# A change to a kernel

A Trainium2 kernel in raw Bass. Each change is traced through the code before it is run; then its result is given, and at the end why.

## The inputs

From the reference program:

~~~python
kernel_name = 'mk_gnn_resnorm_d2_gnn_r8_830ef0'
~~~

The reference program's inputs, by name, type and shape:

~~~text
x: float32 [6250, 64]
src: int32 [200000]
dst: int32 [200000]
edge_type_5: int32 [200000]
edge_weight: float32 [200000]
edge_weight_n2: float32 [200000]
L0_gnn_W0: float32 [5, 64, 64]
L0_gnn_Al0: float32 [5, 64, 64]
L0_gnn_Ar0: float32 [5, 64, 64]
L0_gnn_W1: float32 [5, 64, 64]
L0_gnn_Al1: float32 [5, 64, 64]
L0_gnn_Ar1: float32 [5, 64, 64]
L0_gnn_Wres: float32 [64, 64]
L0_gnn_bres: float32 [64]
L1_gnn_W: float32 [64, 64]
L1_gnn_b: float32 [64]
L1_gnn_deg_coeff: float32 [2]
L1_gnn_coeff_param: float32 [3]
L1_gnn_scale_param: float32 [1]
~~~

## The kernel

This version passes the check below. Parts that the changes do not touch are left out, as marked.

~~~python
from contextlib import ExitStack, contextmanager
import concourse.bass as bass
from concourse import mybir
F32 = mybir.dt.float32
I32 = mybir.dt.int32
ALU = mybir.AluOpType
ACT = mybir.ActivationFunctionType
AX = mybir.AxisListType
DVE, POOL, SP = mybir.EngineType.DVE, mybir.EngineType.Pool, mybir.EngineType.SP
P = 128
F = 64
T = 5
# ... lines 13 to 18 left out
NT = -(-NODES // P)
NPAD = NT * P
# ... lines 21 to 31 left out
STRIP = P
TWIN = 8
GROUPS = ROWS // 2
NGPAD = NPAD + P
# ... lines 36 to 39 left out
SB = 448
NSB = NPAD // SB
PAIRS = GROUPS // 2
# ... lines 43 to 45 left out
CH = 7
# ... lines 47 to 51 left out
def take(eng, sem, n=1):
    eng.wait_ge(sem, n).then_inc(sem, -n)
def build(nc, A, out):
    ctx = ExitStack()
    with ctx:
        scopes = []
        def sem(name, keep=False):
            if keep or not scopes:
                return ctx.enter_context(nc.semaphore(name))
            s = nc.alloc_semaphore(name)
            scopes[-1].append(s)
            return s
# ... lines 64 to 77 left out
        def sb(name, shape, dt=F32, c=ctx):
            return c.enter_context(nc.sbuf_tensor(name, shape, dt))
# ... lines 80 to 86 left out
        x_sb = sb("x_sb", [P, NT, F])
        sums_t = sb("sums_t", [P, NPAD + WIN])
        feat = sums_t[0:F, :]
        skip = sb("skip", [P, NT, F])
# ... lines 91 to 97 left out
        coeff = sb("coeff", [P, 8])
# ... lines 99 to 111 left out
        def chunks(eng, ahead, work):
            ahead(0, 0)
            with eng.Fori(0, NCH // 2) as i:
# ... lines 115 to 120 left out
        with scope() as s1, nc.Block() as block:
# ... lines 122 to 124 left out
            z, lg = (buf.ap().rearrange("p i f -> p (i f)")[:, 0:ROWLEN] for buf in (acc, skip))
            first = sb("first", [P, 2], I32, s1)
# ... lines 127 to 131 left out
            al, ar, wt = ([buf.ap().rearrange("p i f -> p (i f)")[0:F, ROWLEN + k * T * F:ROWLEN + (k + 1) * T * F].rearrange("k (t n) -> k t n", t=T) for k in ks]
                          for buf, ks in ((acc, (0, 1)), (acc, (2, 3)), (skip, (0, 1))))
# ... lines 134 to 150 left out
            def _(sp):
                sp.wait_ge(s_pad, 6)
                sp.dma_start(x_sb[:, 0:NT - 1, :], A["x"][0:(NT - 1) * P, :].rearrange("(i p) f -> p i f", p=P)).then_inc(s_x, 16)
                sp.dma_start(x_sb[0:LAST, NT - 1, :], A["x"][(NT - 1) * P:NODES, :]).then_inc(s_x, 16)
# ... lines 155 to 159 left out
                sp.dma_start(first[0:ROWS - 2, 1:2], A["dst"][0:full].rearrange("(g n) -> g n", n=2 * ROWLEN)[:, 0:1]
                             .rearrange("g (a o) -> g a o", a=1).to_broadcast([GROUPS - 1, 2, 1])).then_inc(s_first, 16)
                sp.dma_start(first[ROWS - 2:ROWS, 1:2], A["dst"][full:full + 1].partition_broadcast(2)).then_inc(s_first, 16)
                sp.wait_ge(s_off, 1)
                sp.dma_start(offs_d.ap(), off_i[0:ROWS, :]).then_inc(s_offd, 16)
                sp.dma_start(firsts_d.ap(), first[0:ROWS, :]).then_inc(s_offd, 16)
# ... lines 166 to 191 left out
            def _(act):
# ... lines 193 to 204 left out
                for l in range(2):
                    act.wait_ge(s_wt, l + 1)
                    act.activation(wt[l][:, :, :], ps_w[l][0:F, 0:T * F].rearrange("k (t n) -> k t n", t=T), ACT.Copy).then_inc(s_wtc, 1)
# ... lines 208 to 212 left out
                def copy(i, q):
                    act.activation(xs[q][:, :].rearrange("p (c f) -> p c f", f=F), x_sb[:, bass.ds(i * CH, CH), :], ACT.Copy).then_inc(s_xs, 1)
                def keep(i, q):
                    take(act, s_xturned)
                    for k, m in ((0, 4), (1, CH - 4)):
                        last = act.activation(feat[:, bass.ds(i * (CH * P) + k * 4 * P, m * P)], ps_turn[q][0:F, k * 512:k * 512 + m * P], ACT.Copy)
# ... lines 219 to 227 left out
                for q in range(2):
                    act.sem_inc(s_turn_free[q], 1)
                with act.Fori(0, JT // 2) as i:
                    for q in range(2):
                        take(act, s_turn_free[q])
                        act.activation(turn[0:ROWS, q, :, :], row[0:ROWS, :, bass.ds(i * (2 * P) + q * P, P)], ACT.Copy).then_inc(s_turn_in[q], 1)
            @block.vector
            def _(dve):
# ... lines 236 to 241 left out
                dve.memset(x_sb[:, NT - 1, :], 0.0).then_inc(s_pad, 1)
# ... lines 243 to 250 left out
                for l in range(2):
                    link(dve.tensor_tensor(al[l][:, :, :], al[l][:, :, :], ar[l][:, :, :], ALU.add))
                link(dve.tensor_reduce(asum[0][:, :, :], al[0].rearrange("k t (h d) -> k t h d", h=HEADS), AX.X, ALU.add))
                dve.tensor_reduce(asum[1][:, :], al[1][:, :, :], AX.X, ALU.add).then_inc(s_asum, 1)
# ... lines 255 to 257 left out
                dve.scalar_tensor_tensor(csm[:, 4:5], cin[:, 3:4], -1.0, cin[:, 3:4], ALU.mult, ALU.max).then_inc(s_csm, 1)
                dve.wait_ge(a, 3)
                link(dve.reciprocal(csm[:, 7:8], csm[:, 3:4]))
                link(dve.tensor_scalar(coeff[:, 0:3], csm[:, 0:3], csm[:, 7:8], None, ALU.mult))
                link(dve.scalar_tensor_tensor(coeff[:, 3:4], cin[:, 3:4], 0.0, csm[:, 6:7], ALU.max, ALU.add))
                link(dve.tensor_tensor(coeff[:, 4:5], coeff[:, 0:1], coeff[:, 1:2], ALU.subtract))
                link(dve.tensor_tensor(coeff[:, 5:6], coeff[:, 0:1], coeff[:, 1:2], ALU.min))
                link(dve.tensor_scalar(coeff[:, 6:7], coeff[:, 4:5], 0.0, 2.0, ALU.is_ge, ALU.mult))
                link(dve.tensor_scalar(coeff[:, 6:7], coeff[:, 6:7], -1.0, None, ALU.add))
                link(dve.tensor_tensor(coeff[:, 5:6], coeff[:, 5:6], coeff[:, 6:7], ALU.mult))
                link(dve.tensor_tensor(coeff[:, 7:8], coeff[:, 2:3], coeff[:, 3:4], ALU.mult))
# ... lines 269 to 272 left out
                link(dve.tensor_scalar(z[R, :], base, deg[R, 0:1], deg[R, 1:2], ALU.mult, ALU.add))
                dve.scalar_tensor_tensor(lg[R, :], z[R, :], -1.0, z[R, :], ALU.mult, ALU.max).then_inc(s_z, 1)
                link(dve.tensor_copy(first[R, 0:1], raw_d[R, 0:1]))
                link(dve.tensor_copy(first_f[R, :], first[R, :]))
                link(dve.tensor_scalar(off_f[R, 0, :], raw_d[R, :].rearrange("p (j q) -> p j q", q=P)[:, :, 0], first_f[R, 1:2], float(STRIP - TWIN), ALU.subtract, ALU.min))
                link(dve.tensor_scalar(off_f[R, 1, :], off_f[R, 0, :], first_f[R, 1:2], None, ALU.add))
                link(dve.memset(off_i[:, :], 0))
                dve.tensor_copy(off_i[R, :].rearrange("p (b k) -> p b k", b=2)[:, :, 0:HT], off_f[R, 0, :].rearrange("p (b k) -> p b k", b=2)).then_inc(s_off, 1)
                dve.scalar_tensor_tensor(row[R, A_IDX, :], raw_s[R, :], float(T), raw_t[R, :], ALU.mult, ALU.add)
# ... lines 282 to 293 left out
                dve.tensor_reduce(bad[R, 5:6], bad[R, 0:5], AX.X, ALU.add).then_inc(s_bad, 1)
                dve.scalar_tensor_tensor(lo, hi[R, :], float(-P), raw_s[R, :], ALU.mult, ALU.add)
                link(dve.scalar_tensor_tensor(key, hi[R, :], float(TWIN), key, ALU.mult, ALU.add))
                link(dve.tensor_tensor(base, raw_s[R, :], raw_d[R, :], ALU.not_equal))
                link(dve.tensor_tensor(base, base, row[R, A_W, :], ALU.mult))
                dve.wait_ge(s_sp, 1)
                link(dve.scalar_tensor_tensor(z[R, :], z[R, :], 0.0, lg[R, :], ALU.max, ALU.add))
                dve.tensor_tensor(base, base, z[R, :], ALU.mult).then_inc(s_rowready, 1)
# ... lines 302 to 307 left out
                for q in range(2):
                    dve.sem_inc(s_turned_free[q], 1)
                with dve.Fori(0, JT // 2) as i:
                    for q in range(2):
                        take(dve, s_turned[q])
                        dve.sem_inc(s_turn_free[q], 1)
                        for h in range(2):
                            last = dve.tensor_copy(edge.ap().rearrange("p a (r j) -> p a r j", j=JT)[:, 3 * h:3 * h + 3, 0:ROWS, bass.ds(2 * i + q, 1)].rearrange("p a r j -> p a (r j)"),
# ... lines 316 to 318 left out
            def _(pe):
# ... lines 320 to 342 left out
                with pe.Fori(0, JT // 2) as i:
# ... lines 344 to 350 left out
        def table_phase(layer):
# ... lines 352 to 354 left out
            with scope() as s2, nc.Block() as block:
# ... lines 356 to 365 left out
                def _(pool):
                    for q in range(2):
                        pool.memset(xt[q][F:P, :], 0.0).then_inc(s_zeros, 1)
                    if layer == 1:
                        pool.wait_ge(s_zeros, 2)
                        pool.tensor_tensor(x_sb[:, :, :], x_sb[:, :, :], bres[:, :].rearrange("p (o f) -> p o f", o=1).to_broadcast([P, NT, F]), ALU.add).then_inc(s_zeros, 1)
                        pool.wait_ge(s_zeros, 3)
                @block.vector
                def _(dve):
                    def inputs(i, q):
                        x = feat[:, bass.ds(i * (CH * P), CH * P)]
                        if layer == 0:
                            dve.tensor_copy(xt[q][0:F, :], x).then_inc(s_in, 1)
                        else:
                            dve.tensor_scalar(low[q][:, :], x, 0.0, None, ALU.min).then_inc(s_low, 1)
                            dve.tensor_scalar(high[q][:, :], x, 0.0, -1.0, ALU.max, ALU.add).then_inc(v, 1)
                            take(dve, v)
                            take(dve, s_exp)
                            dve.tensor_tensor(xt[q][0:F, :], low[q][:, :], high[q][:, :], ALU.add).then_inc(s_in, 1)
                    def messages(i, q):
                        take(dve, s_prod)
                        att = prod[q][:, :, T * F:T * F + natt]
                        dve.scalar_tensor_tensor(lk[q][:, :, :], att, SLOPE, att, ALU.mult, ALU.max).then_inc(s_lk, 1)
                        take(dve, s_att)
                        if layer == 1:
                            dve.tensor_scalar(lk[q][:, :, :], lk[q][:, :, :], 1.0, None, ALU.add).then_inc(v, 1)
# ... lines 392 to 395 left out
                        for c in range(CH):
# ... lines 397 to 405 left out
                            last = dve.tensor_tensor(o, h, g, ALU.mult)
# ... lines 407 to 409 left out
                def _(sp):
                    rows = tab_l[layer].ap().rearrange("(i p t) f -> p i (t f)", p=P, t=T)
                    def store(i, q):
                        take(sp, s_msg)
                        sp.sem_inc(s_prod_free, 1)
                        sp.dma_start(rows[:, bass.ds(i * CH, CH), :], msg[q][:, :, :]).then_inc(s_out[q], 16)
                    for q in range(2):
                        sp.sem_inc(s_out[q], 16)
# ... lines 418 to 430 left out
                def _(act):
# ... lines 432 to 435 left out
                    def products(i, q):
                        take(act, s_prod_free)
                        for c in range(CH):
                            take(act, s_h)
                            if layer:
                                act.activation(skip[:, bass.ds(i * CH + c, 1), :].rearrange("p c f -> p (c f)"), ps_h[c][:, T * F + natt:ncol], ACT.Copy)
                            act.activation(prod[q][:, c, :], ps_h[c][:, 0:T * F + natt], ACT.Copy).then_inc(s_prod if c == CH - 1 else s_h_free, 1)
                        take(act, s_lk)
                        act.sem_inc(s_h_free, 1)
# ... lines 445 to 448 left out
                    act.sem_inc(s_h_free, CH)
                    act.sem_inc(s_prod_free, 2)
                    chunks(act, inputs, products)
        def general_edges(n):
            with scope() as s5, nc.Block() as block:
# ... lines 454 to 461 left out
                def _(dve):
# ... lines 463 to 468 left out
                    with dve.Fori(0, JT) as i:
                        take(dve, s_out)
                        for k, arr in enumerate((A_SRC, A_DST)):
                            last = dve.tensor_copy(edge.ap().rearrange("p a (r j) -> p a r j", j=JT)[:, arr, 0:ROWS, bass.ds(i, 1)].rearrange("p r j -> p (r j)"),
# ... lines 473 to 475 left out
                def _(act):
                    act.wait_ge(s_f, 1)
                    act.sem_inc(s_back, 1)
                    with act.Fori(0, JT) as i:
                        take(act, s_back)
                        act.activation(turn[0:ROWS, :, :], rowf[0:ROWS, :, bass.ds(i * P, P)], ACT.Copy).then_inc(s_in, 1)
                @block.tensor
                def _(pe):
                    with pe.Fori(0, JT) as i:
# ... lines 485 to 501 left out
        def edge_phase(n, tabs, width, key, tables):
            ng = len(tabs)
            with scope() as s3, nc.Block() as block:
# ... lines 505 to 520 left out
                s_key, s_wm, s_sum = sem(f"s_key{n}"), sem(f"s_wm{n}"), sem(f"s_sum{n}")
# ... lines 522 to 527 left out
                def _(pool):
                    def gather(q, first=False):
                        take(pool, s_idx[q])
                        if not first:
# ... lines 532 to 536 left out
                    def scatter(q, done=None):
                        take(pool, s_out)
                        for k in range(BT):
                            if done is not None:
                                pool.wait_ge(s_add[k], done).then_inc(s_out_free[1 - q], 1)
                            pool.indirect_dma_start(tables[k].ap(), bass.IndirectOffsetOnAxis(ap=sidx[:, q, k:k + 1], axis=0),
                                                    outm[:, q, k, :], None, compute_op=ALU.add).then_inc(s_add[k], 16)
# ... lines 544 to 546 left out
                    with pool.Fori(0, NB // 2 - 1) as i:
# ... lines 548 to 558 left out
                def _(act):
                    for q in range(2):
                        act.sem_inc(s_idx_free[q], 1)
                    with act.Fori(0, NB // 2) as i:
                        for q in range(2):
                            take(act, s_idx_free[q])
                            for g in range(ng):
                                last = act.activation(idx[:, q, g, :], edge[:, tabs[g][1], bass.ds(i * (2 * BT) + q * BT, BT)], ACT.Copy)
                            last.then_inc(s_idx[q], 1)
                            act.activation(keyf[:, q, :], edge[:, key, bass.ds(i * (2 * BT) + q * BT, BT)], ACT.Copy).then_inc(s_keyf, 1)
                @block.tensor
                def _(pe):
                    pe.sem_inc(s_key_free, 1)
                    with pe.Fori(0, NB // 2) as i:
                        for q in range(2):
# ... lines 574 to 582 left out
                            last.then_inc(s_sum, 1)
                @block.vector
                def _(dve):
# ... lines 586 to 588 left out
                    for q in range(2):
                        dve.sem_inc(s_out_free[q], BT)
                    with dve.Fori(0, NB // 2) as i:
                        for q in range(2):
# ... lines 593 to 596 left out
                            dve.sem_inc(s_key_free, 1)
                            low = lower[:, :].rearrange("p (o c) -> p o c", o=1).to_broadcast([P, BT, P])
                            link(dve.tensor_tensor(before[:, :, :], same[:, :, :], low, ALU.mult))
# ... lines 600 to 602 left out
                            link(dve.tensor_tensor(dup[:, 2, :], dup[:, 1, :], dup[:, 0, :], ALU.mult))
                            take(dve, s_out_free[q], BT)
                            link(dve.tensor_tensor(sidx[:, q, :], dup[:, 2, :], keyf[:, q, :], ALU.add))
                            dve.wait_ge(s_got[q], i * (16 * BT * ng) + 16 * BT * ng).then_inc(s_idx_free[q], 1)
                            if n < 2:
                                wq = edge[:, A_W, bass.ds(at, BT)].rearrange("p (k o) -> p k o", o=1).to_broadcast([P, BT, F])
                                dve.tensor_tensor(wmsg[:, :, :], rows[:, q, 0, :, :], wq, ALU.mult).then_inc(s_wm, 1)
                            else:
                                link(dve.tensor_tensor(wmsg[:, :, :], rows[:, q, 0, :, 0:F], rows[:, q, 1, :, 0:F], ALU.mult))
                                link(dve.tensor_reduce(sc[:, 0, :], wmsg[:, :, :], AX.X, ALU.add))
                                link(dve.tensor_tensor(sc[:, 1, :], rows[:, q, 0, :, F], rows[:, q, 1, :, F], ALU.mult))
                                link(dve.tensor_scalar(sc[:, 1, :], sc[:, 1, :], EPS_SIM, None, ALU.max))
                                link(dve.reciprocal(sc[:, 2, :], sc[:, 1, :]))
                                link(dve.tensor_tensor(sc[:, 0, :], sc[:, 0, :], sc[:, 2, :], ALU.mult))
                                link(dve.tensor_scalar(sc[:, 3, :], sc[:, 0, :], 0.0, coeff[:, 0:1], ALU.max, ALU.mult))
                                link(dve.tensor_scalar(sc[:, 4, :], sc[:, 0, :], 0.0, coeff[:, 1:2], ALU.min, ALU.mult))
                                link(dve.tensor_tensor(sc[:, 3, :], sc[:, 3, :], sc[:, 4, :], ALU.add))
                                link(dve.tensor_tensor(sc[:, 5, :], sc[:, 3, :], edge[:, A_BASE, bass.ds(at, BT)], ALU.mult))
                                cq = sc[:, 5, :].rearrange("p (k o) -> p k o", o=1).to_broadcast([P, BT, F])
                                dve.tensor_tensor(wmsg[:, :, :], rows[:, q, 1, :, 0:F], cq, ALU.mult).then_inc(s_wm, 1)
                            take(dve, s_sum)
                            dve.sem_inc(s_rows_free[q], 1)
                            dve.tensor_copy(outm[:, q, :, :], ps_sum[:, :].rearrange("p (k f) -> p k f", k=BT)).then_inc(s_out, 1)
        def general_sums(n):
            with scope() as s6, nc.Block() as block:
# ... lines 628 to 636 left out
                def _(dve):
                    for k in range(BT):
                        dve.wait_ge(s_load[k % 2], 16 * (k // 2 + 1))
                        if k:
                            dve.wait_ge(s_used, k)
                            dve.tensor_tensor(acc[:, :, :], acc[:, :, :], buf[k % 2][:, :, :], ALU.add).then_inc(s_used, 1)
                        else:
                            dve.tensor_copy(acc[:, :, :], buf[0][:, :, :]).then_inc(s_used, 1)
                for other in (block.scalar, block.tensor, block.gpsimd):
                    other(lambda eng: eng.sem_inc(v, 1))
# ... lines 647 to 651 left out
        def fast_path(l):
            with scope() as s8, nc.Block() as block:
# ... lines 654 to 679 left out
                def _(pool):
                    for q in range(RB):
                        pool.sem_inc(s_rows_free[q], 1)
                    with pool.Fori(0, LOOPS) as i:
# ... lines 684 to 691 left out
                def _(act):
                    def zero(part, n):
                        return act.activation(part, zcol[:, 0:1].rearrange("p (a b) -> p a b", a=1).to_broadcast([P, n, STRIP]), ACT.Copy)
                    def pieces(k, u):
                        for piece in PER[u]:
# ... lines 697 to 700 left out
                            act.activation(turned[j][:, 0:(b - a) * P], ps_t[j][:, 0:(b - a) * P], ACT.Copy).then_inc(s_t_free, 1)
                            zero(strip[k][:, a:b, :], b - a).then_inc(s_piece, 1)
                    def indices(u, row):
                        act.activation(idx[:, u % RB, :], edge[:, A_IDX, bass.ds(row * JT, JT)], ACT.Copy).then_inc(s_idx[u % RB], 1)
                    for u in range(RB):
                        indices(u, u)
                    for j in range(2):
                        act.sem_inc(s_stored[j], 16)
# ... lines 709 to 711 left out
                    with act.Fori(0, LOOPS) as i:
# ... lines 713 to 721 left out
                def _(sp):
                    def store(slot, k):
                        for n, piece in enumerate(PIECES):
                            take(sp, s_piece)
                            if n == len(PIECES) - 1:
                                sp.sem_inc(s_zeroed[k], 1)
                            a, b = piece[0], piece[-1] + 1
                            j = side(k, piece)
                            sp.dma_start(adj.ap()[l, bass.ds(slot, 1), :, a * P:b * P].rearrange("o w n -> (o w) n"), turned[j][:, 0:(b - a) * P]).then_inc(s_stored[j], 16)
                    with sp.Fori(0, LOOPS) as i:
# ... lines 732 to 735 left out
                def _(pe):
# ... lines 737 to 748 left out
                    pe.sem_inc(s_t_free, 2)
                    with pe.Fori(0, LOOPS) as i:
# ... lines 751 to 764 left out
                def _(dve):
                    dve.memset(zcol[:, :], 0.0).then_inc(s_zc, 1)
                    dve.memset(feat[:, :], 0.0).then_inc(v_agg, 1)
                    dve.sem_inc(v, 1)
                    windows = {}
                    def per_edge(array, at, n, width):
                        return edge[:, array, bass.ds(at, n)].rearrange("p (k o) -> p k o", o=1).to_broadcast([P, n, width])
# ... lines 772 to 774 left out
                    def key(i, n):
                        at = i * (SLOTS * HT) + (n + l * (ET // 2))
                        dve.tensor_scalar(hot_key[:, n % KB, :], iota_f[:, :], edge[:, A_KEY, bass.ds(at, 1)], edge[:, A_BASE, bass.ds(at, 1)],
                                          ALU.is_equal, ALU.mult).then_inc(s_key, 1)
                    def add_sums(u):
                        take(dve, s_agg)
                        dve.sem_inc(s_rows_free[u % RB], 1)
                        take(dve, v_agg)
                        part = feat[:, bass.ds(windows[u], WIN)]
                        dve.tensor_tensor(part, part, ps_sum[u % 2][0:F, 0:WIN], ALU.add).then_inc(v_agg, 1)
# ... lines 785 to 787 left out
                    with dve.Fori(0, LOOPS) as i:
                        for u in range(SLOTS):
                            row = i * SLOTS + u
                            _, (windows[u],) = nc.values_load_multi_w_load_instructions(firsts[0:1, bass.ds(2 * row, 1)], engines=[DVE], min_val=0, max_val=NODES - 1, skip_runtime_bounds_check_because="the windows were checked")
                            e = i * (SLOTS * 8) + (u * 8 + l * ROWS * 8)
                            _, offv = nc.values_load_multi_w_load_instructions(offs[0:1, bass.ds(e, HT)], engines=[DVE], min_val=0, max_val=STRIP - TWIN, skip_runtime_bounds_check_because="the windows were checked")
# ... lines 794 to 797 left out
                            for k in range(HT):
# ... lines 799 to 801 left out
                                part = strip[st][:, :, bass.ds(offv[k], TWIN)]
                                dve.tensor_tensor(part, part, ps_b[n % KB][:, 0:NT * TWIN].rearrange("p (h w) -> p h w", w=TWIN), ALU.add).then_inc(v, 1)
# ... lines 804 to 808 left out
                            if u % 4 == 3:
                                take(dve, v)
                                dve.sem_inc(s_full[st], 1)
                                dve.sem_inc(v, 1)
                            dve.wait_ge(s_got[u % RB], i * (SLOTS // RB * JT * 16) + (u // RB + 1) * JT * 16).then_inc(s_idx_free[u % RB], 1)
                            dve.tensor_tensor(rows[:, u % RB, :, :], rows[:, u % RB, :, :], per_edge(A_W, row * JT, JT, F), ALU.mult).then_inc(s_wm, 1)
# ... lines 815 to 819 left out
        def turn_back(name, cols, k, eye):
            with scope() as s9, nc.Block() as block:
                stage = [sb(f"tb_{name}{q}", [P, CH * P], F32, s9) for q in range(2)]
# ... lines 823 to 825 left out
                def _(pool):
                    pool.sem_inc(s_sp, 1)
                    if k < P:
                        for q in range(2):
                            pool.memset(stage[q][k:P, :], 0.0).then_inc(s_sp, 1)
# ... lines 831 to 834 left out
                def _(act):
                    def keep(i, q):
                        take(act, s_out)
                        act.activation(acc[:, bass.ds(i * CH, CH), :], ps[q][:, 0:CH * F].rearrange("p (c f) -> p c f", f=F), ACT.Copy).then_inc(s_free, 1)
                    chunks(act, nothing, keep)
                @block.vector
                def _(dve):
                    def copy(i, q):
                        take(dve, s_free)
                        dve.tensor_copy(stage[q][0:k, :], cols[0:k, bass.ds(i * (CH * P), CH * P)]).then_inc(s_in, 1)
                    dve.sem_inc(s_free, 2)
                    chunks(dve, nothing, copy)
                @block.tensor
                def _(pe):
                    def turn(i, q):
                        take(pe, s_in)
                        for c in range(CH):
                            last = pe.matmul(ps[q][:, c * F:(c + 1) * F], stage[q][:, c * P:(c + 1) * P], eye, start=True, stop=True)
# ... lines 853 to 856 left out
        def turn_in():
            with scope() as s15, nc.Block() as block:
# ... lines 859 to 862 left out
                def _(pool):
                    pool.sem_inc(s_sp, 1)
# ... lines 865 to 868 left out
                def _(act):
                    with act.Fori(0, NT) as i:
                        take(act, s_out)
                        act.activation(feat[:, bass.ds(i * P, P)], ps[:, :], ACT.Copy).then_inc(s_free, 1)
                @block.vector
                def _(dve):
                    dve.sem_inc(s_free, 1)
                    with dve.Fori(0, NT) as i:
                        take(dve, s_free)
                        dve.tensor_copy(ti[:, :], acc[:, bass.ds(i, 1), :].rearrange("p o f -> p (o f)")).then_inc(s_in, 1)
                    take(dve, s_free)
                @block.tensor
                def _(pe):
                    with pe.Fori(0, NT) as i:
# ... lines 883 to 897 left out
        def layer_norm(dve, link, s_var, s_std, out_ap, src, tmp):
            link(dve.tensor_reduce(mom[:, 0, :], src[:, :, :], AX.X, ALU.add))
            link(dve.tensor_scalar(mom[:, 0, :], mom[:, 0, :], 1.0 / F, None, ALU.mult))
            link(dve.tensor_tensor(src[:, :, :], src[:, :, :], bc_n(mom[:, 0, :]), ALU.subtract))
            link(dve.tensor_tensor(tmp[:, :, :], src[:, :, :], src[:, :, :], ALU.mult))
            link(dve.tensor_reduce(mom[:, 1, :], tmp[:, :, :], AX.X, ALU.add))
            dve.tensor_scalar(mom[:, 1, :], mom[:, 1, :], 1.0 / F, EPS_LN, ALU.mult, ALU.add).then_inc(s_var, 1)
            dve.wait_ge(s_std, 1)
            link(dve.reciprocal(mom[:, 3, :], mom[:, 2, :]))
            return dve.tensor_tensor(out_ap, src[:, :, :], bc_n(mom[:, 3, :]), ALU.mult)
# ... lines 908 to 911 left out
        with ExitStack() as s4:
          unit_t = sb("unit_t", [P, NGPAD], F32, s4)
          wh_g = sb("wh_g", [P, GROUPS, F], F32, s4)
          s_whg = [sem(f"whg{k}", True) for k in range(2)]
          with scope() as s11, nc.Block() as block:
            v, s_var, s_std = sem("v_n1"), sem("s_var1"), sem("s_std1")
            s_stage, s_turned, s_xt, s_wh, s_skip, s_sq, s_nrm, s_tab, s_pad = (sem(f"n_{k}") for k in ("stage", "turned", "xt", "wh", "skip", "sq", "nrm", "tab", "pad"))
            s_rows = sem("n_rows")
            s_min, s_minT, s_u, s_ut, s_u_free = (sem(f"n_{k}") for k in ("min", "minT", "u", "ut", "u_free"))
            stage = [sb(f"nstage{q}", [P, CH * F], F32, s11) for q in range(2)]
# ... lines 922 to 930 left out
            def load_wh(eng, kind, k):
                with eng.Fori(0, GROUPS // 2) as g:
                    at = nc.values_load(firsts[0:1, bass.ds(8 * g + (4 * k + 1), 1)], engines=[kind], min_val=0, max_val=NODES - 1, skip_runtime_bounds_check_because="dst is below the number of nodes")
                    eng.dma_start(wh_g[:, bass.ds(2 * g + k, 1), :], wh_rows.ap()[bass.ds(at, STRIP), :].rearrange("p (o f) -> p o f", o=1)).then_inc(s_whg[k], 16)
            @block.gpsimd
            def _(pool):
# ... lines 937 to 940 left out
                pool.memset(unit_t[:, NPAD:NGPAD], 0.0).then_inc(s_pad, 1)
# ... lines 942 to 944 left out
            def _(sp):
                sp.wait_ge(s_skip, 1)
                sp.dma_start(wh_rows.ap()[0:NPAD, :].rearrange("(i p) f -> p i f", p=P), skip[:, :, :]).then_inc(s_tab, 16)
                sp.dma_start(wh_rows.ap()[NPAD:NGPAD, :].rearrange("(i p) f -> p i f", p=P), skip[:, 0:1, :]).then_inc(s_tab, 16)
                sp.wait_ge(s_tab, 32)
                sp.sem_inc(s_rows, 1)
                load_wh(sp, SP, 1)
            @block.scalar
            def _(act):
                def turned(i, q):
                    take(act, s_turned)
                    for k, m in ((0, 4), (1, CH - 4)):
                        last = act.activation(xt[q][0:F, k * 4 * P:(k * 4 + m) * P], ps_t[0:F, k, 0:m * P], ACT.Copy)
                    last.then_inc(s_xt, 1)
                def unit(i, q):
                    take(act, s_ut)
                    for k, m in ((0, 4), (1, CH - 4)):
                        last = act.activation(unit_t[:, bass.ds(i * (CH * P) + k * 4 * P, m * P)], ps_u[q][:, k, 0:m * P], ACT.Copy)
                    last.then_inc(s_u_free, 1)
                act.wait_ge(s_var, 1)
                act.activation(mom[:, 2, :], mom[:, 1, :], ACT.Sqrt).then_inc(s_std, 1)
                chunks(act, turned, nothing)
                act.wait_ge(s_sq, 1)
                act.activation(norm, mom[:, 0, :], ACT.Sqrt).then_inc(s_nrm, 1)
                chunks(act, nothing, unit)
            @block.tensor
            def _(pe):
                def turn(i, q):
                    take(pe, s_stage)
                    for c in range(CH):
                        last = pe.matmul(ps_t[0:F, c // 4, c % 4 * P:(c % 4 + 1) * P], stage[q][:, c * F:(c + 1) * F], ident[:, :], start=True, stop=True)
                    last.then_inc(s_turned, 1)
                    take(pe, s_xt)
                def products(i, q):
                    for c in range(CH):
                        last = pe.matmul(ps_h[q][:, c * F:(c + 1) * F], xt[q][:, c * P:(c + 1) * P], w2[:, :], start=True, stop=True)
                    last.then_inc(s_wh, 1)
                def unit(i, q):
                    take(pe, s_u)
                    for c in range(CH):
                        last = pe.matmul(ps_u[q][:, c // 4, c % 4 * P:(c % 4 + 1) * P], stage_u[q][:, c, :, :].rearrange("p a f -> p (a f)"), ident[:, :], start=True, stop=True)
                    last.then_inc(s_ut, 1)
                pe.wait_ge(s_pad, 2)
                chunks(pe, turn, products)
                pe.wait_ge(s_min, 1)
                pe.matmul(ps_h[0][0:1, 0:1], low[:, 1:2], ones[:, :], start=True, stop=True).then_inc(s_minT, 1)
                chunks(pe, nothing, unit)
            @block.vector
            def _(dve):
                def link(ins):
                    ins.then_inc(v, 1)
                    take(dve, v)
                def copy(i, q):
                    dve.tensor_copy(stage[q][:, :].rearrange("p (c f) -> p c f", f=F), x_sb[:, bass.ds(i * CH, CH), :]).then_inc(s_stage, 1)
                def bias(i, q):
                    take(dve, s_wh)
                    dve.tensor_tensor(skip[:, bass.ds(i * CH, CH), :], ps_h[q][:, 0:CH * F].rearrange("p (c f) -> p c f", f=F),
                                      b2[:, :].rearrange("p (o f) -> p o f", o=1).to_broadcast([P, CH, F]), ALU.add).then_inc(v, 1)
                def unit(i, q):
                    take(dve, s_u_free)
                    dve.tensor_tensor(stage_u[q][:, :, :, :], skip[:, bass.ds(i * CH, CH), :].rearrange("p c (o f) -> p c o f", o=1).to_broadcast([P, CH, 2, F]),
                                      mom[:, 2, bass.ds(i * CH, CH)].rearrange("p (c a b) -> p c a b", a=1, b=1).to_broadcast([P, CH, 2, F]), ALU.mult).then_inc(s_u, 1)
                link(dve.tensor_tensor(acc[:, :, :], acc[:, :, :], skip[:, :, :], ALU.add))
                link(dve.tensor_tensor(acc[:, :, :], acc[:, :, :], x_sb[:, :, :], ALU.add))
                link(layer_norm(dve, link, s_var, s_std, x_sb[:, :, :], acc, tmp))
                chunks(dve, copy, bias)
                take(dve, v, NCH)
                dve.sem_inc(s_skip, 1)
                link(dve.tensor_tensor(tmp[:, :, :], skip[:, :, :], skip[:, :, :], ALU.mult))
                dve.tensor_reduce(mom[:, 0, :], tmp[:, :, :], AX.X, ALU.add).then_inc(s_sq, 1)
                dve.wait_ge(s_nrm, 1)
                link(dve.tensor_scalar(mom[:, 1, :], norm, TINY, None, ALU.max))
                link(dve.reciprocal(mom[:, 2, :], mom[:, 1, :]))
                dve.sem_inc(s_u_free, 2)
                dve.wait_ge(s_pad, 4)
                dve.tensor_copy(nrm[:, 0:NT - 1], norm[:, 0:NT - 1])
                link(dve.tensor_copy(nrm[0:LAST, NT - 1:NT], norm[0:LAST, NT - 1:NT]))
                link(dve.tensor_reduce(low[:, 0:1], nrm[:, :], AX.X, ALU.min))
                dve.tensor_scalar(low[:, 1:2], low[:, 0:1], 2.0 * EPS_SIM ** 0.5, None, ALU.is_lt).then_inc(s_min, 1)
                dve.wait_ge(s_minT, 1)
                link(dve.scalar_tensor_tensor(flags[0:1, 1:2], ps_h[0][0:1, 0:1], 1.0, flags[0:1, 0:1], ALU.mult, ALU.add))
                chunks(dve, nothing, unit)
                take(dve, s_u_free, 2)
          def finish(eng, s):
            eng.tensor_scalar(skip[:, :, :], skip[:, :, :], coeff[:, 7:8], None, ALU.mult).then_inc(s, 1)
            eng.wait_ge(s, 1)
            eng.tensor_tensor(x_sb[:, :, :], x_sb[:, :, :], skip[:, :, :], ALU.add).then_inc(s, 1)
            eng.wait_ge(s, 2)
          def dense_path():
            with ExitStack() as s12:
                out_t = sums_t
                unit_g = sb("unit_g", [P, PAIRS, STRIP], F32, s12)
# ... lines 1037 to 1054 stand in the diff
                            sp.sem_inc(s_adj_free[k], 1)
                        half = GROUPS // 2
                        with sp.Fori(0, NSB) as b:
                            for p in range(PAIRS):
                                g = 2 * p
                                take(sp, s_adj_free[p % NBUF])
# ... lines 1061 to 1099 stand in the diff
                                            pe.wait_ge(s_whg[k], 16 * (GROUPS // 2))
                                    product(p - LAG)
# ... lines 1102 to 1110 stand in the diff
                    def _(act):
                        def keep(b):
                            take(act, s_o)
                            act.sem_inc(s_adj_free[(PAIRS - 1) % NBUF], 1)
                            act.activation(out_t[:, bass.ds(b * SB, SB)], ps_o[:, 0:SB], ACT.Copy).then_inc(s_o_free, 1)
                        def positive(b, first=False):
                            for p in range(PAIRS):
                                take(act, s_c)
                                act.activation(pos[:, p % 2, :, :], ps_c[p % 2][:, :, 0:SB], ACT.Relu, scale=coeff[:, 4:5]).then_inc(s_pos, 1)
# ... lines 1120 to 1128 stand in the diff
                        keep(NSB - 1)
                        take(act, s_o_free)
                    @block.vector
                    def _(dve):
# ... lines 1133 to 1149 stand in the diff
          with nc.Else():
            with scope() as s16, nc.Block() as block:
                wide = sb("wide", [P, NT, F + 1], F32, s16)
                s_wide, s_w, s_o = sem("s_wide"), sem("s_w"), sem("s_o16")
                @block.vector
                def _(dve):
                    dve.tensor_copy(wide[:, :, 0:F], skip[:, :, :]).then_inc(s_wide, 1)
                    dve.tensor_copy(wide[:, :, F], mom[:, 3, :]).then_inc(s_wide, 1)
                @block.sync
                def _(sp):
                    for k in range(2):
                        sp.wait_ge(s_whg[k], 16 * (GROUPS // 2))
                    sp.wait_ge(s_wide, 2)
                    sp.dma_start(tab_g.ap().rearrange("(i p) f -> p i f", p=P), wide[:, :, :]).then_inc(s_w, 16)
                    sp.wait_ge(s_w, 16)
                for other in (block.scalar, block.tensor, block.gpsimd):
                    other(lambda eng: eng.sem_inc(s_o, 1))
            general_path(2)
            with scope() as _, nc.Block() as block:
                s_sg, s_o = sem("s_sg"), sem("s_other")
                @block.vector
                def _(dve):
                    dve.tensor_scalar(acc[:, :, :], acc[:, :, :], coeff[:, 6:7], None, ALU.mult)
                    finish(dve, s_sg)
                for other in (block.scalar, block.tensor, block.gpsimd, block.sync):
                    other(lambda eng: eng.sem_inc(s_o, 1))
        with scope() as s14, nc.Block() as block:
            nbuf = [sb(f"fin{k}", [P, NT, F], F32, s14) for k in range(2)]
            v, s_var, s_std = sem("v_n2"), sem("s_var2"), sem("s_std2")
            s_fin, s_out = sem("s_fin"), sem("s_out")
            @block.sync
            def _(sp):
                sp.wait_ge(s_fin, 1)
                sp.dma_start(out[0:(NT - 1) * P, :].rearrange("(i p) f -> p i f", p=P), nbuf[1][:, 0:NT - 1, :]).then_inc(s_out, 16)
                sp.dma_start(out[(NT - 1) * P:NODES, :], nbuf[1][0:LAST, NT - 1, :]).then_inc(s_out, 16)
                sp.wait_ge(s_out, 32)
            @block.scalar
            def _(act):
                act.wait_ge(s_var, 1)
                act.activation(mom[:, 2, :], mom[:, 1, :], ACT.Sqrt).then_inc(s_std, 1)
            @block.vector
            def _(dve):
                def link(ins):
                    ins.then_inc(v, 1)
                    take(dve, v)
                link(dve.tensor_tensor(coeff[:, 6:7], coeff[:, 6:7], coeff[:, 3:4], ALU.mult))
                link(dve.scalar_tensor_tensor(acc[:, :, :], acc[:, :, :], coeff[:, 6:7], x_sb[:, :, :], ALU.mult, ALU.add))
                layer_norm(dve, link, s_var, s_std, nbuf[1][:, :, :], acc, nbuf[0]).then_inc(s_fin, 1)
_INS = ["x", "src", "dst", "edge_type_5", "edge_weight", "edge_weight_n2", "L0_gnn_W0", "L0_gnn_Al0", "L0_gnn_Ar0",
        "L0_gnn_W1", "L0_gnn_Al1", "L0_gnn_Ar1", "L0_gnn_Wres", "L0_gnn_bres", "L1_gnn_W", "L1_gnn_b",
        "L1_gnn_deg_coeff", "L1_gnn_coeff_param", "L1_gnn_scale_param"]
def kernel(**inputs):
    import numpy as _np
    import concourse.bacc as _bacc
    from concourse import mybir as _mybir
    from concourse.bass_utils import run_bass_kernel_spmd as _run
    nc = _bacc.Bacc("TRN2", target_bir_lowering=False, num_devices=1)
    arrays, args = {}, {}
    for name in _INS:
        a = _np.ascontiguousarray(inputs[name])
        arrays[f"in_{name}"] = a
        args[name] = nc.dram_tensor(f"in_{name}", a.shape, _mybir.dt.from_np(a.dtype), kind="ExternalInput").ap()
    out = nc.dram_tensor("out", (NODES, F), F32, kind="ExternalOutput").ap()
    build(nc, args, out)
    r = _run(nc, [arrays], core_ids=[0])
    return r.results[0]["out"]
~~~

## The check

Each version is built for the chip and then run in the instruction-level simulator with its race detector on. The run must end, and the outputs must be finite and agree with the reference within bounds. A version can fail by a data race, a semaphore race, a deadlock, NaN or inf, wrong values, a read of memory that it has not written, or a refusal by the build. The simulator fills memory that was never written with NaN and refuses most reads of bytes that still belong to an earlier tile.

## Change 1, to the kernel above

~~~diff
--- before.py
+++ after.py
@@ -1037,18 +1037,23 @@
                 unit_s = sb("unit_s", [P, 2, SB], F32, s12)
                 NBUF = 7
                 adj_b = edge.ap().rearrange("p a e -> p (a e)")[:, 0:NBUF * 2 * SB].rearrange("p (k g n) -> p k g n", k=NBUF, g=2)
-                LAG = 3
-                CB = LAG + 1
-                pos = sb("pos", [P, 2, 2, SB], F32, s12)
-                con = sb("con", [P, CB, 2, SB], F32, s12)
+                LAG = 4
+                CB = 7
                 with scope() as s13, nc.Block() as block:
+                    pos = sb("pos", [P, 2, 2, SB], F32, s13)
+                    con = sb("con", [P, CB, 2, SB], F32, s13)
                     ps_c = [psum(f"ps_c{k}", [P, 2, 512], s13) for k in range(2)]
                     ps_o = psum("ps_o", [P, 512], s13)
-                    s_ug, s_us, s_us_free, s_c, s_pos, s_blend, s_con, s_o, s_o_free = (
-                        sem(f"d_{n}") for n in ("ug", "us", "us_free", "c", "pos", "blend", "con", "o", "o_free"))
-                    s_us0, s_sum = sem("d_us0"), sem("d_sum")
+                    s_ug, s_us, s_us_free, s_c, s_pos, s_blend, s_o, s_o_free = (
+                        sem(f"d_{n}") for n in ("ug", "us", "us_free", "c", "pos", "blend", "o", "o_free"))
+                    s_sum = sem("d_sum")
+                    s_con = [sem(f"d_con{k}") for k in range(2)]
                     s_adj = [sem(f"d_adj{k}") for k in range(NBUF)]
                     s_adj_free = [sem(f"d_adj_free{k}") for k in range(NBUF)]
+                    def weigh(eng, p, b):
+                        eng.wait_ge(s_blend, b * PAIRS + (p + 1))
+                        eng.wait_ge(s_adj[p % NBUF], b * (16 * PAIRS // NBUF) + (p // NBUF + 1) * 16)
+                        eng.tensor_tensor(con[:, p % CB, :, :], con[:, p % CB, :, :], adj_b[:, p % NBUF, :, :], ALU.mult).then_inc(s_con[p % 2], 1)
                     @block.sync
                     def _(sp):
                         for k in range(NBUF):
@@ -1061,39 +1066,47 @@
                                 sp.dma_start(adj_b[:, p % NBUF, :, :], adj.ap()[g // half, g % half + 1:g % half + 3, :, bass.ds(b * SB, SB)].rearrange("g w n -> w g n")).then_inc(s_adj[p % NBUF], 16)
                     @block.gpsimd
                     def _(pool):
+                        def stage(b, q):
+                            take(pool, s_us_free)
+                            pool.tensor_copy(unit_s[:, q, :], unit_t[:, bass.ds(b * SB, SB)]).then_inc(s_us, 1)
+                        pool.sem_inc(s_us_free, 1)
                         with pool.Fori(0, PAIRS) as p:
                             for h in range(2):
                                 at = nc.values_load(firsts[0:1, bass.ds(8 * p + (4 * h + 1), 1)], engines=[POOL], min_val=0, max_val=NODES - 1, skip_runtime_bounds_check_because="dst is below the number of nodes")
                                 pool.tensor_copy(unit_g[h * F:(h + 1) * F, bass.ds(p, 1), :].rearrange("p o w -> p (o w)"), unit_t[h * F:(h + 1) * F, bass.ds(at, STRIP)]).then_inc(s_ug, 1)
                         pool.wait_ge(s_ug, GROUPS)
-                        finish(pool, s_sum)
-                        with pool.Fori(1, NSB) as b:
-                            take(pool, s_us_free)
-                            for h in range(2):
-                                pool.tensor_copy(unit_s[h * F:(h + 1) * F, h, :], unit_t[h * F:(h + 1) * F, bass.ds(b * SB, SB)]).then_inc(s_us, 1)
+                        stage(1, 1)
+                        with pool.Fori(0, NSB // 2 - 1) as i:
+                            for q in range(2):
+                                for p in range(0, PAIRS, 2):
+                                    weigh(pool, p, 2 * i + q)
+                                stage(2 * i + (q + 2), q)
+                        for b in range(NSB - 2, NSB):
+                            for p in range(0, PAIRS, 2):
+                                weigh(pool, p, b)
                     @block.tensor
                     def _(pe):
-                        def cosines(b, p, first):
+                        def cosines(b, q, p, first):
                             if p == 0:
-                                take(pe, s_us, 2)
+                                take(pe, s_us)
                             if first:
                                 pe.wait_ge(s_ug, 2 * (p + 1))
                             if not first or p >= 2:
                                 pe.wait_ge(s_blend, b * PAIRS + (p - 1))
                             for h in range(2):
-                                last = pe.matmul(ps_c[p % 2][:, h, 0:SB], unit_g[:, p, :], unit_s[:, h, :], start=True, stop=True)
+                                last = pe.matmul(ps_c[p % 2][:, h, 0:SB], unit_g[h * F:(h + 1) * F, p, :], unit_s[h * F:(h + 1) * F, q, :], start=True, stop=True)
                             last.then_inc(s_c, 1)
                         def product(p):
                             if p == 0:
                                 take(pe, s_o_free)
-                            take(pe, s_con)
+                            take(pe, s_con[p % 2])
                             for h in range(2):
                                 last = pe.matmul(ps_o[h * F:(h + 1) * F, 0:SB], wh_g[:, 2 * p + h, :], con[:, p % CB, h, :],
                                                  start=(p == 0), stop=(p == PAIRS - 1), skip_group_check=True)
                             last.then_inc(s_adj_free[p % NBUF] if p < PAIRS - 1 else s_o, 1)
-                        def block_of_sources(b, first=False):
+                        def block_of_sources(b, q, first=False):
                             for p in range(PAIRS):
-                                cosines(b, p, first)
+                                cosines(b, q, p, first)
                                 if p >= LAG:
                                     if first and p == LAG:
                                         for k in range(2):
@@ -1102,9 +1115,11 @@
                                 elif not first:
                                     product(PAIRS + p - LAG)
                         pe.sem_inc(s_o_free, 1)
-                        block_of_sources(0, True)
-                        with pe.Fori(1, NSB) as b:
-                            block_of_sources(b)
+                        block_of_sources(0, 0, True)
+                        block_of_sources(1, 1)
+                        with pe.Fori(1, NSB // 2) as i:
+                            for q in range(2):
+                                block_of_sources(2 * i + q, q)
                         for p in range(PAIRS - LAG, PAIRS):
                             product(p)
                     @block.scalar
@@ -1120,9 +1135,7 @@
                                 if p == LAG - 1 and not first:
                                     keep(b - 1)
                             act.sem_inc(s_us_free, 1)
-                        for h in range(2):
-                            act.wait_ge(s_us0, 1)
-                            act.activation(unit_s[h * F:(h + 1) * F, h, :], unit_t[h * F:(h + 1) * F, 0:SB], ACT.Copy).then_inc(s_us, 1)
+                        act.activation(unit_s[:, 0, :], unit_t[:, 0:SB], ACT.Copy).then_inc(s_us, 1)
                         positive(0, True)
                         with act.Fori(1, NSB) as b:
                             positive(b)
@@ -1133,17 +1146,15 @@
                         def blend(p):
                             take(dve, s_pos)
                             dve.scalar_tensor_tensor(con[:, p % CB, :, :], ps_c[p % 2][:, :, 0:SB], coeff[:, 5:6], pos[:, p % 2, :, :], ALU.mult, ALU.add).then_inc(s_blend, 1)
-                        def weigh(p, b):
-                            dve.wait_ge(s_blend, b * PAIRS + (p + 1))
-                            dve.wait_ge(s_adj[p % NBUF], b * (16 * PAIRS // NBUF) + (p // NBUF + 1) * 16)
-                            dve.tensor_tensor(con[:, p % CB, :, :], con[:, p % CB, :, :], adj_b[:, p % NBUF, :, :], ALU.mult).then_inc(s_con, 1)
-                        dve.memset(unit_s[:, :, :], 0.0).then_inc(s_us0, 1)
+                        dve.scalar_tensor_tensor(x_sb[:, :, :], skip[:, :, :], coeff[:, 7:8], x_sb[:, :, :], ALU.mult, ALU.add).then_inc(s_sum, 1)
+                        dve.wait_ge(s_sum, 1)
                         with dve.Fori(0, NSB) as b:
                             blend(0)
                             for p in range(PAIRS):
                                 if p < PAIRS - 1:
                                     blend(p + 1)
-                                weigh(p, b)
+                                if p % 2 == 1:
+                                    weigh(dve, p, b)
                 turn_back("dense", out_t, P, eye2[:, :])
           with nc.If(flag(1) == 0):
             dense_path()
~~~

### Trace

1. Hunks in order.
 - Declarations: `LAG` 3→4, `CB` 4→7. `pos` and `con` move from `s12` to `s13`. `s_us0` goes, `s_con` becomes two semaphores, and `weigh` takes an engine.
 - Pool: new `stage`, one `pool.sem_inc(s_us_free, 1)`, `finish` removed, even `weigh` calls added.
 - PE: `take(pe, s_us)` of 1 instead of 2, half-height cosine operands, `unit_s` slot `q`, loop unrolled by two.
 - ACT: block 0 is staged as one copy into `unit_s[:, 0, :]`.
 - DVE: the memset is replaced by one `scalar_tensor_tensor` on `x_sb`, and only odd `weigh` calls remain.

2. Sizes. `SB` = 448 and NPAD = 128·NT, so NSB = 2·NT/7, which is twice the number of CH = 7 chunks. So NSB is even, and the loops by two cover every block. `16 * PAIRS // NBUF` needs PAIRS to be a multiple of 7, and the old ring `p % 4` crossing blocks needs a multiple of 4. PAIRS = 28 fits both and GROUPS ≤ 64. The new `CB = 7` divides 28, so the ring continues evenly across blocks.

3. Is a `con` slot overwritten before its product reads it? blend(p) takes `s_pos`, ACT gives that after `s_c` for p, and PE issues cosines(p) after product(p-5). Matmuls complete in program order by the Trainium skill's tensor engine page, so `s_c` for p implies product(p-5) is done. Slot p % 7 was last read by product(p-7). For p = 0 of block 1 the previous user is p = 21, and product(22) or earlier is done by then. The ring is safe.

4. The split `weigh`. Pool at p = 0, 2, …, 26 waits `s_blend >= b*28 + p + 1`, and `s_blend` only rises. DVE does p = 1, 3, …, 27 with the same wait. PE takes `s_con[p % 2]`, and each of those semaphores has one producer in order. Pool's write to `con` reaches PE through `s_con[0]`, and the next blend through PE, ACT and `s_pos`. Both operands are SBUF fp32, legal on Pool. For `s_adj`, a buffer refills only after `s_adj_free`, which follows the product that took `s_con`. Nothing is left open here.

5. The half-height matmuls. `unit_g[h*F:(h+1)*F, p, :]` and `unit_s[h*F:(h+1)*F, q, :]` both start at partition 0 or 64, legal row positions. K = 64, M = 128, N = 448. `stage_u` broadcasts features over `[P, CH, 2, F]`, so both halves of `unit_t` carry the same 64 features and the dot product equals the zero-padded one. Could different row tiles meet in one bank? `ps_c` is `[P, 2, 512]` fp32, two banks, and h selects the bank. Row tile h always writes its own bank, and `ps_o` is another bank. No collision follows.

6. The `x_sb` update. `x_sb = skip*coeff[:,7:8] + x_sb` gives what `finish` gave. `skip` is no longer scaled, but the closing block reads only `acc`, `x_sb` and `coeff`. DVE waits on `s_sum` at 1. The value is right.

7. Space. `con` grows from 4·2·448·4 = 14336 to 25088 bytes. It now ends before `turn_back`, whose two stages of 896·4 total 7168, so the peak moves from 14336 + 7168 = 21504 to 25088 on these items. Growth is 3584 bytes and the full total cannot be formed from the printed lines.

8. Slot reuse in `unit_s`. stage(2, 0) overwrites block 0 after `take(pool, s_us_free)`. Pool's initial credit is used by stage(1, 1), so this take needs ACT's `act.sem_inc(s_us_free, 1)` after positive(0), which has taken every `s_c` of block 0. Cosines of block 0 have finished reading slot 0. The last loop trip i = NSB/2-2 stages NSB-2 and NSB-1. Could ACT's credit meet the first take instead? ACT's credit needs cosines beyond p = 4, thus product(0), thus Pool's weigh(0, 0), which comes after stage(1, 1). That order is forced.

9. Progress. At p = 3 of block 1 PE does product(27) of block 0, gives `s_o`, and ACT's keep at `LAG - 1` = 3 takes it. product(0) at p = 4 then takes `s_o_free`. stage(2, 0) follows weigh(26, 0), and PE needs it only at block 2. No cycle appears.

10. Who increments `s_us` before PE's first take? ACT: `act.activation(unit_s[:, 0, :], unit_t[:, 0:SB], ACT.Copy).then_inc(s_us, 1)`. Pool: stage(1, 1) ends in `.then_inc(s_us, 1)`. PE at block 0, p = 0: `take(pe, s_us)`, which is wait ≥ 1 then -1. Is Pool's increment held behind ACT's, or behind PE's take? Before stage(1, 1) Pool does its own `sem_inc(s_us_free, 1)`, its own gathers and `pool.wait_ge(s_ug, GROUPS)`, which Pool itself raises. Then `take(pool, s_us_free)` is met by its own credit. None of these depends on ACT or PE.

11. So the value 1 seen by PE may come from ACT (slot 0 filled) or from Pool (slot 1 filled, slot 0 perhaps unwritten). After the second case cosines(0, 0, 0) reads `unit_s[0:64, 0, :]` with no order to ACT's write. PE's next wait, `pe.wait_ge(s_ug, 2)`, concerns `unit_g` only. In the old code ACT's increments preceded any Pool one, because Pool's first `take(pool, s_us_free)` needed ACT's end of block 0, and PE asked for the pair of two. That protection left with the new initial credit.

12. On the likely timing ACT's 448-element copy ends long before Pool's 56 register-addressed gathers, so the values would come out right in practice. The engines are nonetheless unsynchronized, and the Trainium skill's overview says they meet only through semaphores. A detector that asks which increments can satisfy a wait finds two unordered producers at this first wait.

13. Weighing. Ring, banks, split weighing, counts and arithmetic close. The one open fault is `s_us`, raised by ACT and Pool with nothing between them while PE waits for 1. It is a property of the program rather than of a schedule, and a race detector meets it at the opening of the dense block. The unordered read of slot 0 is its consequence, so a semaphore race is the forecast ahead of a data race.

Verdict before the run: it fails with a semaphore race (chance of passing: 17 in 100).

### Result

The version failed with a semaphore race.

~~~text
SemaphoreRace: Pool (I-9251) increments semaphore 177:d_us from 0 to 1 and is not ordered after PE (I-9534)'s wait for it >= 1, which can be met by Activation (I-10367) (incremented it to 1) and also by this update: on hardware the wait may pass after either.
~~~

## Trying a fix

Steps 10 and 11 found this. In the message, semaphore 177, `d_us`, is raised by Pool I-9251 (`stage`) and Activation I-10367 (the slot 0 copy), unordered before PE I-9534's `take(pe, s_us)`. Each slot of `unit_s` needs its own semaphore.

~~~diff
--- before.py
+++ after.py
@@ -1045,6 +1045,7 @@
                     ps_c = [psum(f"ps_c{k}", [P, 2, 512], s13) for k in range(2)]
                     ps_o = psum("ps_o", [P, 512], s13)
-                    s_ug, s_us, s_us_free, s_c, s_pos, s_blend, s_o, s_o_free = (
-                        sem(f"d_{n}") for n in ("ug", "us", "us_free", "c", "pos", "blend", "o", "o_free"))
+                    s_ug, s_us_free, s_c, s_pos, s_blend, s_o, s_o_free = (
+                        sem(f"d_{n}") for n in ("ug", "us_free", "c", "pos", "blend", "o", "o_free"))
+                    s_us = [sem(f"d_us{k}") for k in range(2)]
                     s_sum = sem("d_sum")
                     s_con = [sem(f"d_con{k}") for k in range(2)]
@@ -1069,5 +1070,5 @@
                         def stage(b, q):
                             take(pool, s_us_free)
-                            pool.tensor_copy(unit_s[:, q, :], unit_t[:, bass.ds(b * SB, SB)]).then_inc(s_us, 1)
+                            pool.tensor_copy(unit_s[:, q, :], unit_t[:, bass.ds(b * SB, SB)]).then_inc(s_us[q], 1)
                         pool.sem_inc(s_us_free, 1)
                         with pool.Fori(0, PAIRS) as p:
@@ -1089,5 +1090,5 @@
                         def cosines(b, q, p, first):
                             if p == 0:
-                                take(pe, s_us)
+                                take(pe, s_us[q])
                             if first:
                                 pe.wait_ge(s_ug, 2 * (p + 1))
@@ -1136,5 +1137,5 @@
                                     keep(b - 1)
                             act.sem_inc(s_us_free, 1)
-                        act.activation(unit_s[:, 0, :], unit_t[:, 0:SB], ACT.Copy).then_inc(s_us, 1)
+                        act.activation(unit_s[:, 0, :], unit_t[:, 0:SB], ACT.Copy).then_inc(s_us[0], 1)
                         positive(0, True)
                         with act.Fori(1, NSB) as b:
~~~

Pool's block 1 increment now goes to slot 1's semaphore. Its first increment on slot 0's comes in `stage(2, 0)`, after ACT's `s_us_free` credit, hence after the PE take of block 0. Later stages follow the same chain, and each ACT credit follows Pool's preceding take through `weigh` and `product`. One semaphore is added. The remaining risk is a fault hidden behind the first, in the split weighing; it looks sound on the printed lines. Chance of passing: 85 in 100.

The patched version passed the check.

The patched version passed, which confirms that the shared `s_us` was the fault and that no second one stopped this check; it was not run on a chip. The patch cures it: each slot's semaphore gets its next increment only after PE's take of the previous one. It adds no wait, gives up no part of the change, costs one more semaphore, and the printed lines show no other place to mend.

## Why change 1 failed

The rule behind the message: an increment that could also meet a wait must be ordered after that wait or after the increments that the wait counted. In the passing kernel PE took 2, and Pool's first take needed ACT's `act.sem_inc(s_us_free, 1)` at the end of `positive(0, True)`.

On a chip the result could be wrong: if Pool came first, PE would read slot 0 unordered with ACT's copy. That order was not run, and it is unlikely behind the 56 gathers.

The trace in hindsight. Steps 10 and 11 decided it, and they hold. Step 12's timing agrees with the message, in which Activation came first. Step 2's PAIRS = 28 is inferred from divisibility and the bound on GROUPS. The patched version passes with ring, split weighing, half-height matmuls, `x_sb` update and space unchanged, which clears them together for the check, though none was tested alone.

To carry over. When two producers raise one semaphore and a change lets one of them run earlier, as Pool's initial credit on `s_us_free` does here, check that each increment which a wait did not count is ordered after that wait or after the increments that it counted; a semaphore per slot gives that order here.
